# A change to a kernel

A Trainium2 kernel in raw Bass. Each change is traced through the code before it is run; then its result is given, and at the end why.

## The inputs

From the reference program:

~~~python
kernel_name = 'mk_macaron_d2_jaxref_r8_d2c130'
~~~

The reference program's inputs, by name, type and shape:

~~~text
L0_attn_x: float32 [8, 512, 128]
L0_attn_W_in: float32 [400, 128]
L0_attn_conv_w: float32 [384, 4]
L0_attn_conv_b: float32 [384]
L0_attn_A_param: float32 [16]
L0_attn_dt_bias: float32 [16]
L0_attn_W_out: float32 [128, 128]
L0_ffn_w_gate: float32 [8, 128]
L0_ffn_W1: float32 [8, 128, 512]
L0_ffn_b1: float32 [8, 512]
L0_ffn_W2: float32 [8, 512, 128]
L0_ffn_b2: float32 [8, 128]
L1_attn_W_q: float32 [128, 128]
L1_attn_W_k: float32 [128, 128]
L1_attn_W_v: float32 [128, 128]
L1_ffn_wqkv: float32 [2, 128, 1536]
L1_ffn_q_scale: float32 [2, 64]
L1_ffn_k_scale: float32 [2, 64]
L1_ffn_wo: float32 [2, 512, 128]
L1_ffn_ln_g: float32 [2, 128]
L1_ffn_ln_b: float32 [2, 128]
L1_ffn_w1: float32 [2, 128, 682]
L1_ffn_b1: float32 [2, 682]
L1_ffn_w2: float32 [2, 341, 128]
L1_ffn_b2: float32 [2, 128]
~~~

## The kernel

This version passes the check below. Parts that the changes do not touch are left out, as marked.

~~~python
import math
from contextlib import ExitStack
import numpy as np
import concourse.bass as bass
from concourse import mybir
F32 = mybir.dt.float32
F32R = mybir.dt.float32r
BF16 = mybir.dt.bfloat16
ALU = mybir.AluOpType
ACT = mybir.ActivationFunctionType
AX = mybir.AxisListType
P = 128
NB = 8
T = 512
TT = T // P
NE = 8
HC = 4
NH = 16
NS = 8
CHUNK = 64
WIN = 64
NW = T // WIN
HP = 4
NHD = 8
DH = 64
HID = 341
MC = 3
MW = 114
LN_EPS = 1e-5
MASKED = -1e30
TOP = 2
HALVES = 2
NH_SEQ = NB // HALVES
CAP = NH_SEQ * T
# ... lines 35 to 48 stand in the diff
    pe.matmul(out, wh, xh, start=start, stop=False)
    pe.matmul(out, wl, xh, start=False, stop=False)
    return pe.matmul(out, wh, xl, start=False, stop=stop)
START = 1
class Phase(ExitStack):
    def __init__(self, nc):
        super().__init__()
        self.nc, self.sems, self.from_zero = nc, [], []
        self.callback(self.clear)
    def sem(self, name):
        self.sems.append(self.nc.alloc_semaphore(name=name))
        return self.sems[-1]
    def zero_sem(self, name):
        self.from_zero.append(self.nc.alloc_semaphore(name=name))
        return self.from_zero[-1]
    def block(self):
        engines = (self.nc.tensor, self.nc.scalar, self.nc.vector, self.nc.gpsimd)
        for i, s in enumerate(self.sems):
            engines[i % len(engines)].sem_inc(s, START)
        self.nc.all_engine_barrier()
        return self.enter_context(self.nc.Block())
    def clear(self):
        if self.sems:
            self.nc.clear_and_free_semaphores(self.sems + self.from_zero)
            self.nc.all_engine_barrier()
class Mem:
    pass
def seq(t, b):
    return t[:, bass.ds(b * T, T)]
def split_weights(dve, pairs, sem, count):
    for raw, hi, lo in pairs:
        dve.tensor_copy(hi, raw).then_inc(sem, 1)
        count += 1
        dve.wait_ge(sem, count)
        dve.tensor_tensor(lo, raw, hi, ALU.subtract).then_inc(sem, 1)
        count += 1
    return count
def load_phase(nc, m, w, x_in, consts, x_sorted):
    with Phase(nc) as c:
        PART = 2
        raw1 = c.enter_context(nc.sbuf_tensor("raw_w1", [P, NE, T], F32))
        raw2 = c.enter_context(nc.sbuf_tensor("raw_w2", [P, NE, HC, P], F32))
        raw_low = c.enter_context(nc.sbuf_tensor("raw_low", [P, P], F32))
        low_in, blanked, spare_out = c.sem("low_in"), c.sem("blanked"), c.sem("spare_out")
        parts = [slice(e, e + PART) for e in range(0, NE, PART)]
        w1_in = [c.sem(f"w1_in{i}") for i in range(len(parts))]
        w2_in = [c.sem(f"w2_in{i}") for i in range(len(parts))]
        rest_in, steps = c.sem("moe_rest_in"), c.sem("moe_split_steps")
        xin = c.enter_context(nc.sbuf_tensor("x_tokens", [P, NB * TT, P], F32))
        consts_in = c.sem("consts_in")
        x_tokens_in = c.sem("x_tokens_in")
        turned = c.sem("x_turned")
        stored = c.sem("x_stored")
        made = c.sem("load_made")
        block = c.enter_context(nc.Block())
        @block.sync
        def _(sp):
            sp.dma_start(m.ident[:], consts["ident"]).then_inc(consts_in, 16)
            sp.dma_start(xin[:], x_in.rearrange("b (t p) d -> p (b t) d", p=P)).then_inc(x_tokens_in, 16)
            sp.dma_start(m.center[:], consts["center"]).then_inc(consts_in, 16)
            sp.dma_start(w.gate[:], consts["gate_t"]).then_inc(rest_in, 16)
            sp.dma_start(m.before[:], consts["before"]).then_inc(rest_in, 16)
            sp.dma_start(m.base0[:], consts["base0"]).then_inc(rest_in, 16)
            sp.dma_start(m.steps[:], consts["steps"]).then_inc(rest_in, 16)
            sp.dma_start(raw_low[:], consts["low"]).then_inc(low_in, 16)
            sp.dma_start(w.b2[:], consts["b2_flat"].to_broadcast([P, NE * P])).then_inc(rest_in, 16)
            sp.dma_start(w.b1[:], consts["b1_flat"].to_broadcast([P, NE * T])).then_inc(rest_in, 16)
            sp.wait_ge(blanked, 2)
            for h in range(HALVES):
                lo = h * HSTRIDE + NE * REGION
                sp.dma_start(x_sorted[lo:lo + REGION, :].rearrange("(s p) d -> p s d", p=P),
                             m.blank[:].unsqueeze(1).to_broadcast([P, REGION // P, P])).then_inc(spare_out, 16)
# ... lines 121 to 145 left out
        def _(pe):
            pe.wait_ge(consts_in, 32)
            pe.wait_ge(x_tokens_in, 16)
            for b in range(NB):
                if b >= 2:
                    pe.wait_ge(stored, b - 1)
                for t in range(TT):
                    tr = pe.transpose(m.ps[:, b % 2, t * P:(t + 1) * P], xin[:, b * TT + t, :], m.ident[:])
                tr.then_inc(turned, 1)
# ... lines 155 to 159 left out
def store_phase(nc, m, out):
    with Phase(nc) as c:
# ... lines 162 to 168 left out
        def _(pe):
            for b in range(NB):
                if b >= 2:
                    pe.wait_ge(ready, b - 1)
                for t in range(TT):
                    col = b * T + t * P
                    tr = pe.transpose(m.ps[:, b % 2, t * P:(t + 1) * P], m.x[:, col:col + P], m.ident[:])
                tr.then_inc(turned, 1)
# ... lines 177 to 188 left out
class Norm:
    def __init__(self, nc, c, m, name, cb, vb, shift=False, switch=False):
        self.m, self.cb, self.vb, self.shift, self.switch = m, cb, vb, shift, switch
        sb = lambda n: c.enter_context(nc.sbuf_tensor(f"{name}_{n}", [P, T], F32))
        self.xs, self.sq, self.rstd, self.out = sb("xs"), sb("sq"), sb("rstd"), sb("xn")
        sem = lambda n: c.sem(f"{name}_{n}")
# ... lines 195 to 197 left out
    def start(self, eng):
        if self.shift:
            eng.memset(self.xs[P // 2:, 0:1], 0.0).then_inc(self.zeroed, 1)
            eng.wait_ge(self.zeroed, START + 1)
    def take(self, eng, n, src, b, after=None):
        eng.wait_ge(self.centred, START + n)
        if self.shift:
            eng.tensor_copy(self.xs[:P // 2, :], src[:P // 2, bass.ds(b * T, T)]).then_inc(self.taken, 1)
            eng.tensor_copy(self.xs[P // 2:, 1:], src[P // 2:, bass.ds(b * T, T - 1)]).then_inc(self.taken, 1)
        else:
            eng.tensor_copy(self.xs[:], seq(src, b)).then_inc(self.taken, 1)
    def centre(self, pe, n, src=None):
# ... lines 210 to 212 left out
        pe.matmul(self.m.ps[:, self.cb, :], self.m.center[:], self.xs[:] if src is None else src, start=True,
# ... lines 214 to 234 left out
def held(nc, engine, table, lo, n, top):
    return nc.values_load_multi_w_load_instructions(
        table[0:1, bass.ds(lo, n)], engines=(engine,), min_val=0, max_val=top,
        skip_runtime_bounds_check_because="the table is made of counts that the shapes bound")[1]
def dispatch_phase(nc, m, app, w, route, x_sorted, y_sorted):
    WAYS = 2
    LB, XB, PB = 4, [5, 6], 7
    with Phase(nc) as c:
        name = f"moe{app}d"
        sb = lambda n, s, d=F32: c.enter_context(nc.sbuf_tensor(f"{name}_{n}", s, d))
        sem = lambda n: c.sem(f"{name}_{n}")
# ... lines 246 to 255 left out
        past, spent = sb("past", [P, HTILE + AFTER, NE]), sb("spent", [P, HTILE + AFTER, NE])
        owner, skipped, row = sb("owner", [P, HTILE + AFTER]), sb("skipped", [P, HTILE + AFTER]), sb("row", [P, HTILE + AFTER])
# ... lines 258 to 263 left out
        def _(pe):
            def tokens(n):
# ... lines 266 to 273 left out
                for t in range(TT):
                    tr = pe.transpose(m.ps[:, XB[n % 2], t * P:(t + 1) * P], xn[:, n % 2, t * P:(t + 1) * P], m.ident[:])
                tr.then_inc(xt_turned, 1)
# ... lines 277 to 297 left out
        def _(act):
            act.preload_act_table_set(EXP_LN)
            for b in range(NB + 2):
                if b < NB:
                    lns[b % WAYS].square(act, b // WAYS)
                if 1 <= b <= NB:
                    lns[(b - 1) % WAYS].scale(act, (b - 1) // WAYS)
                if b >= 2:
                    n = b - 2
                    act.wait_ge(peeled, START + n + 1)
                    act.activation(gate[:], gate[:], ACT.Exp).then_inc(exped, 1)
                    act.wait_ge(xt_turned, START + n + 1)
                    act.activation(route.xt[:, n, :, :].rearrange("q t d -> q (t d)"), m.ps[:, XB[n % 2], :],
                                   ACT.Copy).then_inc(xt_kept, 1)
        @block.vector
        def _(dve):
            count = [0]
            def step(ins_, wait=True):
                ins_.then_inc(chain, 1)
                count[0] += 1
                if wait:
                    dve.wait_ge(chain, START + count[0])
            def gates(n):
                l3 = m.ps[:, LB, :TT * NE].rearrange("p (t e) -> p t e", e=NE)
                dve.wait_ge(logits_done, START + n + 1)
                step(dve.tensor_reduce(peak[:], l3, AX.X, ALU.max))
                dve.tensor_tensor(gate[:], l3, peak[:].unsqueeze(2).to_broadcast([P, TT, NE]),
                                  ALU.subtract).then_inc(peeled, 1)
            def select(n):
                a = gate[:].unsqueeze(2).to_broadcast([P, TT, NE, NE])
                z = gate[:].unsqueeze(3).to_broadcast([P, TT, NE, NE])
                dve.wait_ge(exped, START + n + 1)
                step(dve.tensor_reduce(total[:], gate[:], AX.X, ALU.add), False)
                step(dve.tensor_tensor(more[:], a, z, ALU.is_gt), False)
                step(dve.tensor_tensor(ties[:], a, z, ALU.is_ge))
                step(dve.reciprocal(rtotal[:], total[:]), False)
                step(dve.tensor_tensor(ties[:], ties[:], m.before[:].unsqueeze(1).to_broadcast([P, TT, NE, NE]), ALU.mult))
                step(dve.tensor_tensor(more[:], more[:], ties[:], ALU.max))
                step(dve.tensor_reduce(rank[:], more[:], AX.X, ALU.add))
                dve.wait_ge(ranked, START + n)
                dve.tensor_scalar(chosen[:], rank[:], float(TOP), None, ALU.is_lt).then_inc(selected, 1)
                for k in range(TOP):
                    step(dve.tensor_scalar(picked[:, k, :, :], rank[:], float(k), None, ALU.is_equal), k == TOP - 1)
                step(dve.tensor_tensor(got[:], picked[:], gate[:].unsqueeze(1).to_broadcast([P, TOP, TT, NE]), ALU.mult))
                step(dve.tensor_reduce(gsum[:], got[:], AX.X, ALU.add))
                step(dve.scalar_tensor_tensor(out=route.share[:, n, :, :], in0=gsum[:], scalar=0.5,
                                              in1=rtotal[:].unsqueeze(1).to_broadcast([P, TOP, TT]), op0=ALU.mult, op1=ALU.mult))
            def positions(n):
                p3 = m.ps[:, PB, :TT * NE].rearrange("p (t e) -> p t e", e=NE)
                dve.wait_ge(ranked, START + n + 1)
                step(dve.tensor_tensor(pos[:], p3, base[:].unsqueeze(1).to_broadcast([P, TT, NE]), ALU.add))
                dve.tensor_tensor(base[:], m.ps[:, PB, TT * NE:(TT + 1) * NE], base[:], ALU.add).then_inc(placed, 1)
                step(dve.tensor_tensor(got[:], picked[:], pos[:].unsqueeze(1).to_broadcast([P, TOP, TT, NE]), ALU.mult))
                step(dve.tensor_reduce(place[:], got[:], AX.X, ALU.add))
                dve.tensor_copy(route.index[:, n, :, :], place[:]).then_inc(indexed, 1)
                dve.wait_ge(placed, START + n + 1)
            def table(h):
                one, size = slice(0, 1), HTILE + (AFTER if h == HALVES - 1 else 0)
                tile_no = m.steps[one, CAP // P:CAP // P + size]
                dve.tensor_copy(tails[:, h, :], base[one]).then_inc(tailed, 1)
                step(dve.tensor_tensor(filled[one], base[one], m.base0[one, h, :], ALU.subtract))
                step(dve.tensor_tensor(over[one], filled[one].unsqueeze(2).to_broadcast([1, NE, CAP // P]),
                                       m.steps[one, :CAP // P].unsqueeze(1).to_broadcast([1, NE, CAP // P]), ALU.is_gt))
                step(dve.tensor_reduce(tiles[one], over[one], AX.X, ALU.add))
                step(dve.tensor_tensor(prior[one], m.before[one], tiles[one].unsqueeze(1).to_broadcast([1, NE, NE]), ALU.mult))
                step(dve.tensor_reduce(ends[one], prior[one], AX.X, ALU.add))
                step(dve.tensor_tensor(ends[one], ends[one], tiles[one], ALU.add))
                step(dve.tensor_tensor(past[one, :size], ends[one].unsqueeze(1).to_broadcast([1, size, NE]),
                                       tile_no.unsqueeze(2).to_broadcast([1, size, NE]), ALU.is_le))
                step(dve.tensor_reduce(owner[one, :size], past[one, :size], AX.X, ALU.add), False)
                step(dve.tensor_tensor(spent[one, :size], past[one, :size], tiles[one].unsqueeze(1).to_broadcast([1, size, NE]), ALU.mult))
                step(dve.tensor_reduce(skipped[one, :size], spent[one, :size], AX.X, ALU.add))
                step(dve.tensor_tensor(row[one, :size], tile_no, skipped[one, :size], ALU.subtract))
# ... lines 371 to 376 stand in the diff
                step(dve.tensor_copy(route.owner[:, lo:lo + size], owner[one, :size]))
            step(dve.memset(route.owner[:, :GROUP], 0), False)
            step(dve.memset(route.rows[:, :GROUP], 0), False)
            step(dve.tensor_copy(base[:], m.base0[:, 0, :]))
            for b in range(NB + 3):
                if 1 <= b <= NB:
                    if b - 1 >= 2:
                        dve.wait_ge(xt_turned, START + b - 2)
                    lns[(b - 1) % WAYS].norm(dve, (b - 1) // WAYS, xn[:, (b - 1) % 2, :])
                if 2 <= b <= NB + 1:
                    gates(b - 2)
                if b >= 3:
                    positions(b - 3)
                    if (b - 3) % NH_SEQ == NH_SEQ - 1:
                        h = (b - 3) // NH_SEQ
                        table(h)
                        if h + 1 < HALVES:
                            step(dve.tensor_copy(base[:], m.base0[:, h + 1, :]))
                if 2 <= b <= NB + 1:
                    select(b - 2)
        @block.gpsimd
        def _(pool):
            for n in range(NH_SEQ):
                pool.wait_ge(xt_kept, START + n + 1)
                pool.wait_ge(indexed, START + n + 1)
                for t in range(TT):
                    for k in range(TOP):
                        pool.indirect_dma_start(
                            x_sorted[:, :], bass.IndirectOffsetOnAxis(ap=route.index[:, n, k, t:t + 1], axis=0),
                            route.xt[:, n, t, :], None).then_inc(scattered, 16)
                    if t % BURST == BURST - 1:
                        pool.wait_ge(scattered, 16 * TOP * (TT * n + t + 1))
        if app == 0:
            @block.sync
            def _(sp):
                wide = y_sorted.rearrange("(p f c r) d -> f p c (r d)", p=P, f=FILL, r=WIDE)
                for f in range(FILL):
                    sp.dma_start(wide[f], m.x[:, NB * T:NB * T + WIDE * P].unsqueeze(1).to_broadcast([P, ROWS // P // FILL // WIDE, WIDE * P])).then_inc(m.y_blank, 16)
                for h in range(HALVES):
                    sp.wait_ge(tailed, START + h + 1)
                    at = held(nc, mybir.EngineType.SP, tails[:, h, :], 0, NE, ROWS - P)
                    for e in range(NE):
                        sp.dma_start(x_sorted[bass.ds(at[e], P), :], m.blank[:]).then_inc(blank_out, 16)
# ... lines 420 to 460 stand in the diff
                pe.wait_ge(gl_done, START + ROUND * i + q - 1)
                for k in range(HC):
                    tr = pe.transpose(m.ps[:, GB[q % 2], k * P:(k + 1) * P], g[:, q % 2, k, :], m.ident[:])
                tr.then_inc(g_turned, 1)
            def down(i, q, e):
                pe.wait_ge(gl_done, START + ROUND * i + q + 1)
                pe.wait_ge(y_done, START + ROUND * i + q - 1)
                bank = m.ps[:, YB[q % 2], :]
                flat = w.w2[:].rearrange("p e k s d -> p (e k s d)")
                for k in range(HC):
                    at = lambda n: flat[:, bass.ds(e * (HC * 2 * P) + k * 2 * P, n)]
                    pe.matmul(bank[:, :2 * P], gh[:, q % 2, k, :], at(2 * P), start=k == 0, stop=False)
                    mm = pe.matmul(bank[:, :P], gl[:, q % 2, k, :], at(P), start=False, stop=k == HC - 1)
                mm.then_inc(down_done, 1)
            def round_of(i, first=False):
# ... lines 476 to 485 stand in the diff
                        down(i, q - 3, es[q - 3 + GROUP])
            turn_x(0, 0)
            round_of(0, first=True)
            with pe.Fori(0, NR - 1) as b:
                round_of(b + 1)
            es = held(nc, mybir.EngineType.PE, route.owner, NTILE, GROUP, NE - 1)
            turn_g(NR - 1, ROUND - 2)
            down(NR - 1, ROUND - 3, es[GROUP - 3])
            turn_g(NR - 1, ROUND - 1)
            down(NR - 1, ROUND - 2, es[GROUP - 2])
            down(NR - 1, ROUND - 1, es[GROUP - 1])
# ... lines 497 to 503 stand in the diff
                act.wait_ge(g_turned, START + ROUND * i + q - 1)
                act.activation(g[:, q % 2, :, :].rearrange("p k d -> p (k d)"), pre[:, q % 2, :], ACT.Gelu).then_inc(gelued, 1)
            def upper(i, q):
                act.wait_ge(g_turned, START + ROUND * i + q + 1)
                act.wait_ge(down_done, START + ROUND * i + q - 1)
                act.activation(gh[:, q % 2, :, :].rearrange("p k d -> p (k d)"), m.ps[:, GB[q % 2], :],
# ... lines 510 to 519 stand in the diff
            act.preload_act_table_set(GELU)
            keep_x(0, 0)
            round_of(0, first=True)
            with act.Fori(0, NR - 1) as b:
                round_of(b + 1)
            upper(NR - 1, ROUND - 2)
            upper(NR - 1, ROUND - 1)
# ... lines 527 to 533 stand in the diff
                dve.wait_ge(up_done, START + ROUND * i + q + 1)
                dve.wait_ge(gelued, START + ROUND * i + q - 1)
                dve.tensor_tensor(pre[:, q % 2, :], m.ps[:, UB[q % 2], :], w.b1[:, bass.ds(e * T, T)], ALU.add).then_inc(biased, 1)
            def lower(i, q):
                dve.wait_ge(gh_done, START + ROUND * i + q + 1)
                dve.tensor_tensor(gl[:, q % 2, :, :].rearrange("p k d -> p (k d)"), m.ps[:, GB[q % 2], :],
# ... lines 540 to 559 stand in the diff
            round_of(0, first=True)
            with dve.Fori(0, NR - 1) as b:
                round_of(b + 1)
            es = held(nc, mybir.EngineType.DVE, route.owner, NTILE, GROUP, NE - 1)
            keep_y(NR - 1, ROUND - 4, es[0])
            lower(NR - 1, ROUND - 2)
            keep_y(NR - 1, ROUND - 3, es[1])
            lower(NR - 1, ROUND - 1)
            keep_y(NR - 1, ROUND - 2, es[2])
            keep_y(NR - 1, ROUND - 1, es[3])
        @block.gpsimd
        def _(pool):
            for n in range(NH_SEQ, NB):
                for t in range(TT):
                    for k in range(TOP):
                        pool.indirect_dma_start(
                            x_sorted[:, :], bass.IndirectOffsetOnAxis(ap=route.index[:, n, k, t:t + 1], axis=0),
# ... lines 577 to 584 stand in the diff
                        pool.indirect_dma_start(
                            route.yg[:, n, k, t, :], None, y_sorted[:, :],
                            bass.IndirectOffsetOnAxis(ap=route.index[:, n, k, t:t + 1], axis=0)).then_inc(gathered, 16)
                    if t % BURST == BURST - 1:
                        pool.wait_ge(gathered, 16 * TOP * (TT * n + t + 1))
        @block.sync
        def _(sp):
# ... lines 592 to 625 stand in the diff
        sb = lambda n, s: c.enter_context(nc.sbuf_tensor(f"{name}_{n}", s, F32))
        sem = lambda n: c.sem(f"{name}_{n}")
        acc = sb("acc", [P, 2, TT, P])
        first_done, summed, turned, x_done = sem("first_done"), sem("summed"), sem("turned"), sem("x_done")
        y_in = [c.zero_sem(f"{name}_y_in{n}") for n in range(NH_SEQ, NB)]
        block = c.block()
        @block.gpsimd
        def _(pool):
            for n in range(NH_SEQ, NB):
                for t in range(TT):
                    for k in range(TOP):
                        pool.indirect_dma_start(
                            route.yg[:, n, k, t, :], None, y_sorted[:, :],
                            bass.IndirectOffsetOnAxis(ap=route.index[:, n, k, t:t + 1], axis=0)).then_inc(y_in[n - NH_SEQ], 16)
        @block.vector
        def _(dve):
            def add(n):
                dve.wait_ge(turned, START + n + 1)
                xb = m.x[:, n * T:(n + 1) * T]
                dve.tensor_tensor(xb, m.ps[:, n % 2, :], xb, ALU.add).then_inc(x_done, 1)
            for n in range(NB):
                if n >= NH_SEQ:
                    dve.wait_ge(y_in[n - NH_SEQ], 16 * TOP * TT)
                if n >= 2:
                    dve.wait_ge(turned, START + n - 1)
                for t in range(TT):
                    dve.tensor_scalar(acc[:, n % 2, t, :], route.yg[:, n, 0, t, :], route.share[:, n, 0, t:t + 1], None,
                                      ALU.mult).then_inc(first_done, 1)
                for t in range(TT):
                    dve.wait_ge(first_done, START + TT * n + t + 1)
                    dve.scalar_tensor_tensor(out=acc[:, n % 2, t, :], in0=route.yg[:, n, 1, t, :],
                                             scalar=route.share[:, n, 1, t:t + 1], in1=acc[:, n % 2, t, :], op0=ALU.mult,
                                             op1=ALU.add).then_inc(summed, 1)
                if n >= 1:
                    add(n - 1)
            add(NB - 1)
        @block.tensor
        def _(pe):
            for n in range(NB):
                pe.wait_ge(summed, START + TT * (n + 1))
                if n >= 2:
                    pe.wait_ge(x_done, START + n - 1)
                for t in range(TT):
                    tr = pe.transpose(m.ps[:, n % 2, t * P:(t + 1) * P], acc[:, n % 2, t, :], m.ident[:])
                tr.then_inc(turned, 1)
def moe_route(nc, c):
    route = Mem()
    sb = lambda n, s, d=F32: c.enter_context(nc.sbuf_tensor(f"route_{n}", s, d))
    route.index, route.share = sb("index", [P, NB, TOP, TT], mybir.dt.uint32), sb("share", [P, NB, TOP, TT])
    route.owner, route.rows = sb("owner", [1, NTAB + GROUP], mybir.dt.int32), sb("rows", [1, NTAB + GROUP], mybir.dt.int32)
    route.yg = sb("yg", [P, NB, TOP, TT, P])
    route.xt = route.yg[:, NH_SEQ:, :, :, :].rearrange("q n k t d -> q (n k t d)").rearrange("q (n t d) -> q n t d", n=NB, t=TT)
    return route
def moe_weights(nc, c):
    w = Mem()
    sb = lambda n, s, d=F32: c.enter_context(nc.sbuf_tensor(n, s, d))
    w.w1h, w.w1l = sb("w1h", [P, NE, T], F32R), sb("w1l", [P, NE, T], F32R)
    w.w2 = sb("w2", [P, NE, HC, 2, P], F32R)
    w.b1, w.gate = sb("b1", [P, NE * T]), sb("w_gate", [P, NE])
    w.b2 = sb("b2", [P, NE * P])
    return w
def ssm_phase(nc, m, ins, route):
    with Phase(nc) as c:
        sb = lambda n, s, d=F32: c.enter_context(nc.sbuf_tensor(f"ssm_{n}", s, d))
        sem = lambda n: c.sem(f"ssm_{n}")
        ln = Norm(nc, c, m, "ssm_ln", 0, 1)
        DTB, ZB = 2, 3
        CONV = 4
        XB = [4, 5]
        XSTART, XRATE = 4, 2
        w_in = sb("w_in", [P, 3 * P])
        w_dt, w_dtx = sb("w_dt", [P, 2 * P - NH]), sb("w_dtx", [P, P])
# ... lines 698 to 715 left out
        xrep, cg_done, y_done, d1_done = sem("xrep"), sem("cg_done"), sem("y_done"), sem("d1_done")
# ... lines 717 to 737 left out
        def _(pe):
            def heads_x(p):
                if p >= 2:
                    pe.wait_ge(d1_done, START + p - 1)
                pe.matmul(m.ps[:, XB[p % 2], :], spread_p[:, p, :], cbx[:, 2, :], start=True, stop=True).then_inc(xrep, 1)
            def heads_y(p):
                pe.wait_ge(cg_done, START + p + 1)
                pe.matmul(m.ps[:, 7, :], gather_p[:, p, :], cg[:, p % 2, :], start=(p == 0),
                          stop=(p == NS - 1)).then_inc(y_done, 1)
# ... lines 747 to 811 left out
        def _(dve):
            count = [0]
            def step(ins_):
                ins_.then_inc(chain, 1)
                count[0] += 1
                dve.wait_ge(chain, START + count[0])
# ... lines 818 to 836 left out
            def head_states(p):
                s = p % 2
                dve.wait_ge(xrep, START + p + 1)
                dve.tensor_tensor(d1[:, s, :], m.ps[:, XB[s], :], be[:], ALU.mult).then_inc(d1_done, 1)
                dve.wait_ge(d1_done, START + p + 1)
                step(dve.tensor_tensor_scan(g[:, s, :], carry[:, 1, :], d1[:, s, :], 0.0, ALU.mult, ALU.add))
                if p >= 2:
                    dve.wait_ge(y_done, START + p - 1)
# ... lines 845 to 876 left out
            dve.wait_ge(y_done, START + NS)
# ... lines 878 to 915 left out
def gated_weights(nc, c, m):
    ws = []
    sb = lambda n, s, d=F32: c.enter_context(nc.sbuf_tensor(n, s, d))
    m.ident_bf, m.masks = sb("ident_bf", [P, P], BF16), sb("masks_bf", [P, 2, T], BF16)
    m.tiny, m.unscale = sb("tiny", [P, 1]), sb("unscale", [P, 2])
    for l in range(2):
# ... lines 922 to 926 left out
        w.bias, w.b2 = sb(f"w1_bias{l}", [P, 2 * MC]), sb(f"b2_{l}", [P, 1])
# ... lines 928 to 930 left out
def last_combine_phase(nc, m, route, y_sorted, ws, ins):
    WAYS, WB = 2, 7
    with Phase(nc) as c:
        sb = lambda n, s, d=F32: c.enter_context(nc.sbuf_tensor(f"last_{n}", s, d))
        sem = lambda n: c.sem(f"last_{n}")
# ... lines 936 to 948 left out
        def _(sp):
# ... lines 950 to 952 left out
            for l, w in enumerate(ws):
# ... lines 954 to 956 left out
                sp.dma_start(w.b2[:], ins["b2_gated"][l]).then_inc(rest2_in, 16)
            sp.wait_ge(rest2_in, START + 32)
        @block.gpsimd
        def _(pool):
            for n in range(NH_SEQ, NB):
                for t in range(TT):
                    for k in range(TOP):
                        pool.indirect_dma_start(
                            route.yg[:, n, k, t, :], None, y_sorted[:, :],
                            bass.IndirectOffsetOnAxis(ap=route.index[:, n, k, t:t + 1], axis=0)).then_inc(y_in[n - NH_SEQ], 16)
                pool.wait_ge(y_in[n - NH_SEQ], 16 * TOP * TT)
        @block.vector
        def _(dve):
# ... lines 970 to 1006 left out
            dve.tensor_copy(m.ident_bf[:], m.ident[:])
# ... lines 1008 to 1021 left out
        def _(pe):
            def bias(l):
# ... lines 1024 to 1026 left out
                for i in range(2 * MC):
                    lo = (i // MC) * HID + (i % MC) * MW
                    n = min(MW, HID - (i % MC) * MW)
                    at = l * 2 * MC + i
                    mm = pe.matmul(m.ps[:n, WB, at:at + 1], raw1s[:, l, lo:lo + n], lnw[:, l, 1:2], start=True, stop=True)
                mm.then_inc(biased, 1)
            for n in range(NB + 2):
                if n < NB:
# ... lines 1035 to 1037 left out
                    for t in range(TT):
                        tr = pe.transpose(m.ps[:, n % 2, t * P:(t + 1) * P], acc[:, n % 2, t, :], m.ident[:])
                    tr.then_inc(turned, 1)
# ... lines 1041 to 1063 left out
def macaron_phase(nc, m, app, ws, route):
    A, K, S, O, V, F, G = 0, 1, 2, 4, 5, 6, 7
    NT = T // P
# ... lines 1067 to 1073 left out
    with Phase(nc) as c:
        name = f"mac{app}"
        sb = lambda n, s, d=F32: c.enter_context(nc.sbuf_tensor(f"{name}_{n}", s, d))
        sem = lambda n: c.sem(f"{name}_{n}")
# ... lines 1078 to 1093 left out
        taken, hi_done, split = sem("taken"), sem("hi_done"), sem("split")
# ... lines 1095 to 1102 left out
        pv_done, ot_kept, y_done, u_done, v_kept = sem("pv_done"), sem("ot_kept"), sem("y_done"), sem("u_done"), sem("v_kept")
# ... lines 1104 to 1113 left out
        def _(pe):
            def project(k, j, t, lay, which):
# ... lines 1116 to 1120 left out
                if which == 2:
# ... lines 1122 to 1124 left out
                    mm3(pe, m.ps[:, V, :], x, (w.h[:, 2, :], w.l[:, 2, :])).then_inc(v_projected, 1)
                    return
                if which == 1 and t % 2 == 0:
                    pe.wait_ge(split, START + 2 * j + t // 2 + 1)
# ... lines 1129 to 1132 left out
                mm3(pe, m.ps[:, A + which, :], x, (w.h[:, which, :], w.l[:, which, :])).then_inc(qk_projected, 1)
            def turn_qk(k, t):
# ... lines 1135 to 1139 left out
                for which, kept, done in ((1, kt_kept, k_turned), (0, qt_kept, q_turned)):
                    if not live(k + 1):
                        pe.wait_ge(kept, START + k)
                    for p in range(HP):
                        tr = pe.transpose(m.ps[:, A + which, p * P:(p + 1) * P], qkn[:, t % 2, which, p * P:(p + 1) * P], m.ident[:])
                    tr.then_inc(done, 1)
            def sims(n, t):
# ... lines 1147 to 1156 left out
                for p in range(HP):
                    for k in range(2):
                        for r in range(H2):
                            rows = slice(DH * r, DH * r + DH)
                            lo = t * P + k * WIN
                            mm = pe.matmul(m.ps[k * WIN:(k + 1) * WIN, S + r, p * P:(p + 1) * P],
                                           qt[rows, p, k * WIN:(k + 1) * WIN], kt[rows, p, lo:lo + 2 * WIN],
                                           start=False, stop=True, skip_group_check=True)
                mm.then_inc(sim_done, 1)
            def turn_probs(n, r):
# ... lines 1167 to 1169 left out
                for p in range(HP):
                    tr = pe.transpose(m.ps[:, S + r, p * P:(p + 1) * P], probs[:, r, p, :], m.ident[:])
                tr.then_inc(pt_done[r], 1)
# ... lines 1173 to 1187 left out
            def output(k, j, lay):
# ... lines 1189 to 1194 left out
                mm.then_inc(y_done, 1)
# ... lines 1196 to 1208 left out
            def up(j, lay, part, i, bank, sem_, count):
# ... lines 1210 to 1215 left out
                mm3(pe, m.ps[:width[i], bank, :], (w.w1h[:, cols], w.w1l[:, cols]), (fh[:], fl[:])).then_inc(up_done, 1)
# ... lines 1217 to 1226 left out
            def item(i, lay=None):
                for t in range(NT):
                    n = i * NT + t
                    before = (i, t - 1) if t else (i - 1, NT - 1)
                    ahead = (i + (t + 3) // NT, (t + 3) % NT)
# ... lines 1232 to 1238 left out
                    project(n + 3, *ahead, lay, 1)
# ... lines 1240 to 1243 left out
                    project(n + 3, *ahead, lay, 0)
                    if t == 2:
                        down(i - 2, lay)
                    project(n + 3, *ahead, lay, 2)
# ... lines 1248 to 1269 left out
        def _(act):
# ... lines 1271 to 1284 left out
            def keep_v(k, j, t):
# ... lines 1286 to 1288 left out
                if live(k - NT):
                    act.wait_ge(pv_done, PV_BASE + k - NT + 1)
                    last, at = (j, t - 3) if t == 3 else (j - 1, t + 1)
                    act.wait_ge(v_copied[at], START + V_MOVES[at] * (last + 1))
# ... lines 1293 to 1338 left out
            def item(i, lay=None):
                for t in range(NT):
                    n = i * NT + t
                    ahead = (i + (t + 3) // NT, (t + 3) % NT)
# ... lines 1343 to 1353 left out
                    keep_v(n + 3, *ahead)
# ... lines 1355 to 1373 left out
        def _(dve):
# ... lines 1375 to 1418 left out
            def keep_out(k):
# ... lines 1420 to 1422 left out
                dve.wait_ge(y_done, START + k)
                dve.tensor_copy(ot[:].rearrange("q p k -> q (p k)"), m.ps[:, O, :]).then_inc(ot_kept, 1)
            def add_out(k, j, t, lay):
                if not live(k):
                    return
                cols = bass.ds(start_of(j, lay) + t * P, P)
                dve.wait_ge(y_done, START + k + 1)
# ... lines 1430 to 1452 left out
            def f_add(j, lay):
# ... lines 1454 to 1456 left out
                cols = bass.ds(start_of(j, lay), T)
                dve.wait_ge(down_done, START + j + 1)
                dve.scalar_tensor_tensor(out=m.u[:, cols], in0=m.ps[:, G, :], scalar=ws[l].b2[:, 0:1], in1=m.u[:, cols],
# ... lines 1460 to 1464 left out
            def item(i, lay=None):
                for t in range(NT):
                    n = i * NT + t
                    before = (i, t - 1) if t else (i - 1, NT - 1)
                    ahead = (i + (t + 3) // NT, (t + 3) % NT)
# ... lines 1470 to 1486 left out
                    rotate(n + 3, *ahead, lay)
# ... lines 1488 to 1502 left out
        def _(pool):
            def shifted(dst, sem_, j, lay):
                cols = start_of(j, lay)
                pool.tensor_copy(dst[:P // 2, :], m.u[:P // 2, bass.ds(cols, T)]).then_inc(sem_, 1)
                pool.tensor_copy(dst[P // 2:, 1:], m.u[P // 2:, bass.ds(cols, T - 1)]).then_inc(sem_, 1)
            def take(j, lay):
                if not there(j):
                    return
                pool.wait_ge(split, START + 2 * j)
# ... lines 1512 to 1526 left out
            def lower(j, s):
# ... lines 1528 to 1531 left out
                pool.tensor_tensor(hl[:, cols], hs[:, cols], hh[:, cols], ALU.subtract).then_inc(split, 1)
# ... lines 1533 to 1632 left out
def global_phase(nc, m, ins):
    with Phase(nc) as c:
        sb = lambda n, s, d=F32: c.enter_context(nc.sbuf_tensor(f"glob_{n}", s, d))
        sem = lambda n: c.sem(f"glob_{n}")
# ... lines 1637 to 1639 left out
        xh, xl = sb("xh", [P, T], F32R), sb("xl", [P, T], F32R)
# ... lines 1641 to 1643 left out
        w_in, steps, hi_done, split, projected = sem("w_in"), sem("steps"), sem("hi_done"), sem("split"), sem("projected")
# ... lines 1645 to 1658 left out
        def _(pe):
# ... lines 1660 to 1662 left out
            with pe.Fori(0, NB) as b:
                ln.variance(pe, b + 1)
                pe.wait_ge(split, START + b + 1)
                for k in (1, 0, 2):
# ... lines 1667 to 1672 left out
                    mm3(pe, m.ps[:, Q + k, :], (wh[:, k, :], wl[:, k, :]), (xh[:], xl[:])).then_inc(projected, 1)
# ... lines 1674 to 1704 left out
        def _(dve):
            def halves(n):
                dve.wait_ge(projected, START + 3 * n)
                dve.wait_ge(ln.normed, START + n + 1)
                dve.tensor_copy(xh[:], ln.out[:]).then_inc(hi_done, 1)
                dve.wait_ge(hi_done, START + n + 1)
                dve.tensor_tensor(xl[:], ln.out[:], xh[:], ALU.subtract).then_inc(split, 1)
# ... lines 1712 to 1716 left out
            with dve.Fori(0, NB) as b:
                dve.wait_ge(split, START + b + 1)
# ... lines 1719 to 1736 left out
def constants():
    k = {"ident": IDENT, "center": IDENT - np.float32(1.0 / P)}
    e = np.arange(NE)
    base0 = np.arange(HALVES)[:, None] * HSTRIDE + e[None, :] * REGION
    k["base0"] = np.tile(base0.astype(np.float32), (P, 1, 1))
    k["steps"] = np.tile(np.concatenate([np.arange(CAP // P) * P, np.arange(HTILE + AFTER)]).astype(np.float32), (P, 1))
    k["low"] = np.triu(np.ones((P, P), np.float32), 1)
    k["before"] = np.tile((e[None, :] < e[:, None]).astype(np.float32), (P, 1, 1))
    r = np.arange(P)
    sp = np.zeros((P, NS, P), np.float32)
# ... lines 1747 to 1761 left out
    first = np.where(seen & (key >= WIN), 0.0, MASKED)
    rows = [np.concatenate([w0, later]) for w0 in (first, later)]
    k["masks"] = np.tile(np.stack(rows, 1), (1, 1, HP)).astype(np.float32)
# ... lines 1765 to 1779 left out
def build(nc, ins, out):
    with ExitStack() as c:
        m = Mem()
        sb = lambda n, s, d=F32: c.enter_context(nc.sbuf_tensor(n, s, d))
        m.x = sb("x", [P, (NB + 2) * T])
        m.ident, m.center, m.mean_of = sb("ident", [P, P]), sb("center", [P, P]), sb("mean_of", [P, P])
        m.eps, m.before = sb("eps", [P, 1]), sb("before", [P, NE, NE])
        m.ps = c.enter_context(nc.psum_tensor("banks", [P, 8, T], F32))
        m.base0, m.steps = sb("base0", [P, HALVES, NE]), sb("steps", [P, CAP // P + HTILE + AFTER])
        m.low_bf, m.ones_bf = sb("low_bf", [P, P], BF16), sb("ones_bf", [P, P], BF16)
        m.blank = sb("blank", [P, P])
        x_sorted = nc.dram_tensor("x_sorted", [ROWS, P], F32)
        y_sorted = nc.dram_tensor("y_sorted", [ROWS, P], F32)
        route = moe_route(nc, c)
        with ExitStack() as moe:
            w = moe_weights(nc, moe)
            with Phase(nc) as fill:
                m.y_blank = fill.sem("y_blank")
                load_phase(nc, m, w, ins["L0_attn_x"], ins, x_sorted.ap())
                dispatch_phase(nc, m, 0, w, route, x_sorted.ap(), y_sorted.ap())
                experts_phase(nc, m, 0, w, route, x_sorted.ap(), y_sorted.ap())
                combine_phase(nc, m, 0, route, y_sorted.ap())
            ssm_phase(nc, m, ins, route)
            dispatch_phase(nc, m, 1, w, route, x_sorted.ap(), y_sorted.ap())
            experts_phase(nc, m, 1, w, route, x_sorted.ap(), y_sorted.ap())
        with ExitStack() as gated:
            m.u = gated.enter_context(nc.sbuf_tensor("u", [P, (NB + 2) * T], F32))
            ws = gated_weights(nc, gated, m)
            last_combine_phase(nc, m, route, y_sorted.ap(), ws, ins)
# ... lines 1809 to 1843 left out
USED = ["L0_attn_x", "L0_ffn_W1", "L0_ffn_W2", "gate_t", "b1_flat", "b2_flat", "before", "base0", "steps", "low", "ident", "center",
# ... lines 1845 to 1859 left out
~~~

## The check

Each version is built for the chip and then run in the instruction-level simulator with its race detector on. The run must end, and the outputs must be finite and agree with the reference within bounds. A version can fail by a data race, a semaphore race, a deadlock, NaN or inf, wrong values, a read of memory that it has not written, or a refusal by the build. The simulator fills memory that was never written with NaN and refuses most reads of bytes that still belong to an earlier tile.

## Change 1, to the kernel above

~~~diff
--- before.py
+++ after.py
@@ -35,14 +35,15 @@
 GROUP = 4
 HTILE = 40
 NTILE = HALVES * HTILE
-AFTER = 2 * GROUP
+RING = 4
+AFTER = RING * GROUP
 NTAB = NTILE + AFTER
 REGION = CAP + P
 HSTRIDE = (NE + 1) * REGION
 ROWS = HALVES * HSTRIDE
 FILL = 3
 WIDE = 6
-BURST = 2
+BURST = 4
 SS_SCALE = 65536.0
 def mm3(pe, out, w, x, start=True, stop=True):
     (wh, wl), (xh, xl) = w, x
@@ -371,6 +372,7 @@
                 step(dve.tensor_scalar(row[one, :size], row[one, :size], float(P), float(h * HSTRIDE), ALU.mult, ALU.add))
                 step(dve.scalar_tensor_tensor(out=row[one, :size], in0=owner[one, :size], scalar=float(REGION),
                                               in1=row[one, :size], op0=ALU.mult, op1=ALU.add))
+                step(dve.tensor_scalar(row[one, :size], row[one, :size], float((h + 1) * HSTRIDE - P), None, ALU.min))
                 lo = h * HTILE + GROUP
                 step(dve.tensor_copy(route.rows[:, lo:lo + size], row[one, :size]), False)
                 step(dve.tensor_scalar(owner[one, :size], owner[one, :size], float(NE - 1), None, ALU.min))
@@ -420,41 +422,41 @@
                 sp.wait_ge(blank_out, START + 16 * NE * HALVES)
 def experts_phase(nc, m, app, w, route, x_sorted, y_sorted):
     XB, UB, GB, YB = 0, [1, 2], [3, 4], [5, 6]
-    ROUND = 2 * GROUP
+    ROUND = RING * GROUP
     NR = NTILE // ROUND
     with Phase(nc) as c:
         name = f"moe{app}e"
         sb = lambda n, s, d=F32: c.enter_context(nc.sbuf_tensor(f"{name}_{n}", s, d))
         sem = lambda n: c.sem(f"{name}_{n}")
-        xs = sb("xs", [P, 2, GROUP, P])
+        xs = sb("xs", [P, RING, GROUP, P])
         xh, xl = sb("xh", [P, 2, GROUP, P], F32R), sb("xl", [P, 2, GROUP, P], F32R)
         pre, g = sb("pre", [P, 2, T]), sb("g", [P, 2, HC, P])
         gh, gl = sb("gh", [P, 2, HC, P], F32R), sb("gl", [P, 2, HC, P], F32R)
-        y = sb("y", [P, GROUP, P])
+        y = sb("y", [P, ROUND, P])
         x_turned, xh_done, split, up_done, biased = (sem(n) for n in ("x_turned", "xh_done", "split", "up_done", "biased"))
         y_copied = sem("y_copied")
         scattered, gathered = c.zero_sem(f"{name}_scattered"), c.zero_sem(f"{name}_gathered")
         gelued, g_turned, gh_done, gl_done, down_done, y_done = (
             sem(n) for n in ("gelued", "g_turned", "gh_done", "gl_done", "down_done", "y_done"))
-        x_in = [sem(f"x_in{i}") for i in range(2)]
-        y_out = [sem(f"y_out{i}") for i in range(GROUP)]
+        x_in = [sem(f"x_in{i}") for i in range(RING)]
+        y_out = [sem(f"y_out{i}") for i in range(ROUND)]
         block = c.block()
         @block.tensor
         def _(pe):
             def turn_x(i, k):
-                pe.wait_ge(x_in[k % 2], START + 16 * GROUP * (i + k // 2 + 1))
-                pe.wait_ge(split, START + 2 * i + k)
+                pe.wait_ge(x_in[k % RING], START + 16 * GROUP * (i + k // RING + 1))
+                pe.wait_ge(split, START + RING * i + k)
                 for t in range(GROUP):
-                    tr = pe.transpose(m.ps[:, XB, t * P:(t + 1) * P], xs[:, k % 2, t, :], m.ident[:])
+                    tr = pe.transpose(m.ps[:, XB, t * P:(t + 1) * P], xs[:, k % RING, t, :], m.ident[:])
                 tr.then_inc(x_turned, 1)
             def up(i, q, e):
                 if q % GROUP == 0:
-                    pe.wait_ge(split, START + 2 * i + q // GROUP + 1)
+                    pe.wait_ge(split, START + RING * i + q // GROUP + 1)
                 pe.wait_ge(biased, START + ROUND * i + q - 1)
                 cols = bass.ds(e * T, T)
                 flat = lambda t: t[:].rearrange("p e t -> p (e t)")[:, cols]
                 k, t = q // GROUP, q % GROUP
-                mm3(pe, m.ps[:, UB[q % 2], :], (xh[:, k, t, :], xl[:, k, t, :]),
+                mm3(pe, m.ps[:, UB[q % 2], :], (xh[:, k % 2, t, :], xl[:, k % 2, t, :]),
                     (flat(w.w1h), flat(w.w1l))).then_inc(up_done, 1)
             def turn_g(i, q):
                 pe.wait_ge(gelued, START + ROUND * i + q + 1)
@@ -476,10 +478,8 @@
                 es = held(nc, mybir.EngineType.PE, route.owner, ROUND * i, ROUND + GROUP, NE - 1)
                 for q in range(ROUND):
                     up(i, q, es[q + GROUP])
-                    if q == 1:
-                        turn_x(i, 1)
-                    if q == GROUP + 1:
-                        turn_x(i, 2)
+                    if q % GROUP == 1:
+                        turn_x(i, q // GROUP + 1)
                     if q >= 2 or not first:
                         turn_g(i, q - 2)
                     if q >= 3 or not first:
@@ -497,7 +497,7 @@
         @block.scalar
         def _(act):
             def keep_x(i, k):
-                act.wait_ge(x_turned, START + 2 * i + k + 1)
+                act.wait_ge(x_turned, START + RING * i + k + 1)
                 act.activation(xh[:, k % 2, :, :].rearrange("p t d -> p (t d)"), m.ps[:, XB, :], ACT.Copy).then_inc(xh_done, 1)
             def gelu(i, q):
                 act.wait_ge(biased, START + ROUND * i + q + 1)
@@ -510,10 +510,8 @@
                                ACT.Copy).then_inc(gh_done, 1)
             def round_of(i, first=False):
                 for q in range(ROUND):
-                    if q == 1:
-                        keep_x(i, 1)
-                    if q == GROUP + 1:
-                        keep_x(i, 2)
+                    if q % GROUP == 1:
+                        keep_x(i, q // GROUP + 1)
                     if q >= 2 or not first:
                         upper(i, q - 2)
                     gelu(i, q)
@@ -527,7 +525,7 @@
         @block.vector
         def _(dve):
             def keep_x(i, k):
-                dve.wait_ge(xh_done, START + 2 * i + k + 1)
+                dve.wait_ge(xh_done, START + RING * i + k + 1)
                 dve.tensor_tensor(xl[:, k % 2, :, :].rearrange("p t d -> p (t d)"), m.ps[:, XB, :],
                                   xh[:, k % 2, :, :].rearrange("p t d -> p (t d)"), ALU.subtract).then_inc(split, 1)
             def bias(i, q, e):
@@ -540,20 +538,18 @@
                                   gh[:, q % 2, :, :].rearrange("p k d -> p (k d)"), ALU.subtract).then_inc(gl_done, 1)
             def keep_y(i, q, e):
                 dve.wait_ge(down_done, START + ROUND * i + q + 1)
-                dve.wait_ge(y_out[q % GROUP], START + 16 * (2 * i + q // GROUP))
-                dve.tensor_tensor(y[:, q % GROUP, :], m.ps[:, YB[q % 2], :P], w.b2[:, bass.ds(e * P, P)], ALU.add).then_inc(y_copied, 1)
+                dve.wait_ge(y_out[q % ROUND], START + 16 * (i + q // ROUND))
+                dve.tensor_tensor(y[:, q % ROUND, :], m.ps[:, YB[q % 2], :P], w.b2[:, bass.ds(e * P, P)], ALU.add).then_inc(y_copied, 1)
                 dve.wait_ge(y_copied, START + ROUND * i + q + 1)
-                dve.tensor_tensor(y[:, q % GROUP, :], m.ps[:, YB[q % 2], P:2 * P], y[:, q % GROUP, :], ALU.add).then_inc(y_done, 1)
+                dve.tensor_tensor(y[:, q % ROUND, :], m.ps[:, YB[q % 2], P:2 * P], y[:, q % ROUND, :], ALU.add).then_inc(y_done, 1)
             def round_of(i, first=False):
                 es = held(nc, mybir.EngineType.DVE, route.owner, ROUND * i, ROUND + GROUP, NE - 1)
                 for q in range(ROUND):
                     if q >= 4 or not first:
                         keep_y(i, q - 4, es[q])
                     bias(i, q, es[q + GROUP])
-                    if q == 1:
-                        keep_x(i, 1)
-                    if q == GROUP + 1:
-                        keep_x(i, 2)
+                    if q % GROUP == 1:
+                        keep_x(i, q // GROUP + 1)
                     if q >= 2 or not first:
                         lower(i, q - 2)
             keep_x(0, 0)
@@ -577,8 +573,8 @@
                             route.xt[:, n, t, :], None).then_inc(scattered, 16)
                     if t % BURST == BURST - 1:
                         pool.wait_ge(scattered, 16 * TOP * (TT * (n - NH_SEQ) + t + 1))
-            for i in range(GROUP):
-                pool.wait_ge(y_out[i], START + 16 * HTILE // GROUP)
+            for i in range(ROUND):
+                pool.wait_ge(y_out[i], START + 16 * len(range(i, HTILE, ROUND)))
             for n in range(NH_SEQ):
                 for t in range(TT):
                     for k in range(TOP):
@@ -592,34 +588,32 @@
             def load(n, at):
                 if n == HTILE // GROUP:
                     sp.wait_ge(scattered, 16 * TOP * TT * (NB - NH_SEQ))
-                if n >= 2:
-                    sp.wait_ge(x_turned, START + n - 1)
+                if n >= RING:
+                    sp.wait_ge(x_turned, START + n - RING + 1)
                 for t in range(GROUP):
-                    sp.dma_start(xs[:, n % 2, t, :], x_sorted[bass.ds(at[t], P), :]).then_inc(x_in[n % 2], 16)
+                    sp.dma_start(xs[:, n % RING, t, :], x_sorted[bass.ds(at[t], P), :]).then_inc(x_in[n % RING], 16)
             def store(n, at):
                 sp.wait_ge(y_done, START + n + 1)
-                sp.dma_start(y_sorted[bass.ds(at, P), :], y[:, n % GROUP, :]).then_inc(y_out[n % GROUP], 16)
-            def rows_of(n, size):
-                return held(nc, mybir.EngineType.SP, route.rows, GROUP * (n + 1), GROUP * size, ROWS - P)
-            first = rows_of(0, 2)
-            load(0, first[:GROUP])
-            load(1, first[GROUP:])
+                sp.dma_start(y_sorted[bass.ds(at, P), :], y[:, n % ROUND, :]).then_inc(y_out[n % ROUND], 16)
+            def rows_of(n):
+                return held(nc, mybir.EngineType.SP, route.rows, GROUP * (n + 1), GROUP, ROWS - P)
+            for n in range(RING):
+                load(n, rows_of(n))
             if app == 0:
                 sp.wait_ge(m.y_blank, 16 * FILL)
             for n in range(NTILE // GROUP):
-                at = rows_of(n - 1, 1) if n else None
-                ahead = rows_of(n + 2, 1)
-                load(n + 2, ahead)
+                at = rows_of(n - 1) if n else None
+                load(n + RING, rows_of(n + RING))
                 if n:
                     for t in range(GROUP):
                         store((n - 1) * GROUP + t, at[t])
-            at = rows_of(NTILE // GROUP - 1, 1)
+            at = rows_of(NTILE // GROUP - 1)
             for t in range(GROUP):
                 store(NTILE - GROUP + t, at[t])
-            for i in range(GROUP):
-                sp.wait_ge(y_out[i], START + 16 * NTILE // GROUP)
-            for k in range(2):
-                sp.wait_ge(x_in[k], START + 16 * GROUP * (NTILE // GROUP // 2 + 1))
+            for i in range(ROUND):
+                sp.wait_ge(y_out[i], START + 16 * (NTILE // ROUND))
+            for k in range(RING):
+                sp.wait_ge(x_in[k], START + 16 * GROUP * (NTILE // ROUND + 1))
 def combine_phase(nc, m, app, route, y_sorted):
     with Phase(nc) as c:
         name = f"moe{app}c"
~~~

### Trace

1. The diff in order.
   - Constants: `RING = 4`, `AFTER` 8 to 16, `BURST` 2 to 4. These resize `m.steps`, `past`, `spent`, `owner`, `skipped`, `row` and the route tables.
   - `table`: a `min` on `row`.
   - Experts setup: `ROUND` 8 to 16, `NR` 10 to 5, `xs` 4 slots, `y` 16 slots, 4 `x_in` and 16 `y_out` semaphores.
   - PE: `turn_x`, `up` and the turn schedule.
   - ACT and DVE: `keep_x` counts and schedule; DVE `keep_y` slots and waits.
   - Pool: the `y_out` waits before the gathers.
   - SP: `load`, `store`, `rows_of`, prologue of four loads, loop distance, final waits.

2. Table sizes. `NTAB` = 80+16 = 96, so `route.rows` has 100 entries. `table(0)` writes 4..43. `table(1)` has size 56 and writes 44..99. `memset` fills 0..3. The furthest read is `rows_of(23)`, entries 96..99. The PE's held window in round 4 is 64..83 and the tail window is 80..83. `tile_no` takes `m.steps` from 16 to 72; the tensor and `constants()` both have 16+56 = 72. All reads lie inside written entries.

3. Can a spare tile's row leave DRAM? Each half holds 4·512·2 = 4096 picks, so between 32 and 39 tiles are in use. Spare local tile 55 gets number 55−32 = 23 in the spare region, but `REGION` = 2176 rows is only 17 tiles. The new `min` limits it to `(h+1)*HSTRIDE - P`, which for h=1 is `ROWS - P`, the last tile of the spare region. `load_phase` fills that whole region with `m.blank` for both halves. The `min` has the same operand form as the `owner` clamp, and `step` waits on `chain` before `row` is copied. Real tiles lie lower, and so are unchanged.

4. Could the clamp make two stores collide? Only tiles 0..79 are stored. Local tile 39 has spare number at most 7, below 17, so no stored row is clamped. Duplicates occur only among loads of tiles 80..95, which are reads.

5. `BURST = 4`. With TT=4 the wait falls at t=3, for 16·2·(4n+4), that is all eight DMAs of that n. At dispatch n=3 it demands 512, all scatters issued. In experts at n=7 it is again 512, which equals `16 * TOP * TT * (NB - NH_SEQ)`. Does `xt` get reused inside the burst? Each n has its own slice, which the eight scatters in flight only read, and they write different destination rows. `combine_phase` already issues 32 indirect DMAs without a wait between them, so eight is not a new queue depth.

6. Loads. Chunk c goes to slot c%4, and `x_in[c%4]` gains 64 per chunk. `turn_x(i,k)` is chunk 4i+k and waits START+64·(i+k//4+1). Chunk 0 waits 1+64, chunk 4 as (0,4) waits 1+128, chunk 20 as (4,4) waits 1+384. Slot 0 receives chunks 0,4,...,20, six in all, so 384 is reached.
   Can a later load's increments fill an earlier wait? `load(c)` with c≥4 waits `x_turned` ≥ START+c−3, which means chunk c−4 has been transposed, after its `x_in` wait. That also orders the overwrite of the slot. The Trainium skill's DMA page warns that several DMAs on one semaphore give meaning only at the full count; all four tile loads are demanded here, and the next group is held back.

7. Transposes and `xh`. `turn_x` waits `split` ≥ START+4i+k, the previous chunk subtracted from bank 0, so the single `XB` bank is free. ACT waits START+4i+k+1 turned, and DVE the same count of `xh_done`. q = 1,5,9,13 call k = 1..4, one per chunk, with (i,4) being chunk 4(i+1). `up` reads slot k%2, and 4i is even, so the parity equals the chunk's. Chunk c overwrites the halves of c−2 after its transpose, which the PE issued behind every `up` of c−2. The TensorE page of the Trainium skill says matmuls start and complete in program order, which orders that overwrite.

8. `y` slots. `keep_y(i,q)` waits `y_out[q%16]` ≥ START+16·(i+q//16). Tile 0 waits 1. Tile 16 as (1,0) waits 17. Tile 12 is done in round 1 as (1,−4): slot 12, i+q//16 = 0, wait 1, correct. Tile 79 as (4,15) waits 65, four stores. `store(79)` uses slot 15. Each slot gets 5 stores, and the final wait is START+80. `es[q]` still means tile 16i+q−4, `es[q+4]` tile 16i+q, and `down` uses `es[q+1]` for tile q−3. The tail's four entries are tiles 76..79.

9. Pool gathers. They need tiles 0..39 stored. For i=0..7, `len(range(i,40,16))` is 3 (0,16,32), so 49; for i=8..15 it is 2 (8,24), so 33. Could the next store's partial increments make up the count? Store 48+i follows `y_done` of a tile whose `keep_y` waited for 49, and store 40 follows a wait for 33. Each waited value is therefore a completed set. Stores of half 1 touch half-1 rows only, while gathers of n<4 read half-0 rows.

10. Half boundary on SP. The `scattered` wait is at n=10, tiles 40..43, reached in loop trip 6. The chunks loaded before it are 0..9, all half 0. The pool's scatters wait on nothing from experts, so SP is freed. `sp.wait_ge(m.y_blank, ...)` remains ahead of the first store.

11. Deadlock. Trip n of SP waits for chunk n turned, then issues stores of chunk n−1. Turning n needs `x_in` of chunk n, issued four trips earlier, and `split` of chunk n−1. The PE reaches it at the second tile of chunk n−1, needing `biased` and earlier `gl_done`, `y_done` of tiles two or three chunks' positions back at most within chunk n−2. Those `keep_y` waits concern stores 16 tiles back, already issued in trip n−5 or so. At trip 19, load 23 waits START+20, and the PE turns chunks through 20. There is no cycle.

12. Space. Persistent tensors: x 20480, small tensors about 3200, route about 34080, weights 86048, together about 143800 bytes. Experts: xs 8192, xh/xl 8192, pre 4096, g 4096, gh/gl 8192, y 8192, together 40960. The total is about 184800 against about 212,800 usable. Other phases grow by under 1 KiB. Experts semaphores number 34, small against the 256 on the core, of which some are reserved.

13. Register use. `held` now returns 20 values on PE and DVE instead of 12. The SP code already makes many successive unrolled `held` calls, so registers are reused, but the limit for live values is not printed and the Trainium skill does not say. This is a residual build risk.

14. Weighing. No fault follows from the printed lines. The riskiest new access is the load of tiles 80..95 past the spare region, closed by the added `min` to `(h+1)*HSTRIDE - P`. The next is slot reuse in `y`, closed by the `y_out[q % ROUND]` wait. The forecast is a pass, with register pressure as the main doubt.

Verdict before the run: it passes the check (chance of passing: 83 in 100).

### Result

The version passed the check. It also gave the right result on a Trainium2 chip.

## Why change 1 passed

A near version read memory that it had not written, or went out of bounds:

~~~text
OOBError: RegAP byte_offset=20054016 out of bounds for memref x_sorted with byte size max_offset=20054016
~~~

From that version to this one:

~~~diff
--- before.py
+++ after.py
@@ -373,4 +373,5 @@
                 step(dve.scalar_tensor_tensor(out=row[one, :size], in0=owner[one, :size], scalar=float(REGION),
                                               in1=row[one, :size], op0=ALU.mult, op1=ALU.add))
+                step(dve.tensor_scalar(row[one, :size], row[one, :size], float((h + 1) * HSTRIDE - P), None, ALU.min))
                 lo = h * HTILE + GROUP
                 step(dve.tensor_copy(route.rows[:, lo:lo + size], row[one, :size]), False)
~~~

The change loads `RING` chunks ahead, so `AFTER` is 16 and `table(1)` writes 56 rows, local tiles 0 to 55. Each half holds 4·512·2 = 4096 picks, which fill 32 to 39 tiles. The rest point into the spare region, which has `REGION` = 2176 rows, or 17 tiles. If the half uses 38 tiles or fewer, local tile 55 has spare number 17 or more and starts past the region.

In half 1 that region is the end of `x_sorted`. Spare number 17 starts at row 19584 + 17408 + 2176 = 39168 = `ROWS`, and 39168·512 bytes = 20054016. That is the near version's `byte_offset` and its limit. The message names only `x_sorted`; that the access is one of the last prefetch loads is likely.

The added `min` with `float((h + 1) * HSTRIDE - P)` caps the row at the last spare tile, which `load_phase` has filled with `m.blank`. Only loads of tiles past `NTILE` are ever capped. Stored spare tiles have numbers of at most 7, so no stored row changes. The earlier kernel had `AFTER` = 8, so its highest spare number was 47 − 32 = 15, inside the 17 tiles. The rule comes from the code's arithmetic and the message's bounds check.

The trace in hindsight. The forecast was right. Step 3 decided it: spare number 23 at worst against 17 tiles, and the `min` to `ROWS - P` for half 1. Step 4 completed it by showing that no stored row is capped.



Step 13 left a guess about live registers for 20 held values; the build accepted them, which settles that doubt. The simulator pass and the reported right chip result also agree with the slot, semaphore and space counts of steps 6 to 12, for the inputs run.

To carry over. When a prefetch distance grows, recompute the address of the last prefetched padding tile at the fewest used tiles, compare it with the padding region and the tensor's end, and check that any clamp leaves stored rows alone.
